# A change to a kernel

A Trainium2 kernel in Tile for eight cores. Each change is traced through the code before it is run; then its result is given, and at the end why.

## The inputs

From the reference program:

~~~python
kernel_name = 'mk_macaron_d1_jaxref_r4_7d5bcb'
_drawn_inputs = setup_float32
def setup_float32(seed: int=0):
    np.random.seed(seed)
    _w = jnp.asarray
    def _L0_attn_setup():
        import jax, jax.numpy as jnp
        import numpy as np
        LOCAL_RADIUS = 127
        TOKENS_PER_BLOCK = 16
        NEG = -1000000000.0
        def _concat_3_blocks(x):
            p = jnp.pad(x, [(0, 0), (1, 1), (0, 0), (0, 0), (0, 0)])
            return jnp.concatenate([p[:, :-2], p[:, 1:-1], p[:, 2:]], axis=2)
        def _softmax_with_extra_logit(x, axis=-1):
            m = jnp.maximum(jax.lax.stop_gradient(x.max(axis, keepdims=True)), 0)
            unnorm = jnp.exp(x - m)
            denom = unnorm.sum(axis, keepdims=True) + jnp.exp(-m)
            return unnorm / denom
        key = jax.random.key(0)
        ks = jax.random.split(key, 5)
        B, L, D, H, dh = (2, 1024, 256, 16, 64)
        return {'x': jax.random.normal(ks[0], (B, L, D), jnp.float32), 'Wq': jax.random.normal(ks[1], (D, H, dh), jnp.float32) * 0.02, 'Wk': jax.random.normal(ks[2], (D, H, dh), jnp.float32) * 0.02, 'Wv': jax.random.normal(ks[3], (D, H, dh), jnp.float32) * 0.02, 'Wo': jax.random.normal(ks[4], (H, dh, D), jnp.float32) * 0.02}
    _L0_attn_in = _L0_attn_setup()
    def _L0_ffn_setup():
        import jax, jax.numpy as jnp
        import numpy as np
        EPS = 1e-08
        def _ternary_linear(x, w):
            alpha = jnp.mean(jnp.abs(w))
            w_t = jnp.sign(w) * (jnp.abs(w) > 0.5 * alpha).astype(w.dtype)
            w_q = w + jax.lax.stop_gradient(w_t - w)
            d = x.shape[-1]
            rms = jnp.sqrt(jnp.sum(x * x, axis=-1, keepdims=True)) / jnp.sqrt(jnp.asarray(d, x.dtype))
            x_norm = x / (rms + EPS)
            return jnp.einsum('bsd,fd->bsf', x_norm, w_q)
        key = jax.random.key(0)
        k1, k2, k3 = jax.random.split(key, 3)
        d_model, d_ff = (256, 1024)
        B, S = (4, 1024)
        x = jax.random.normal(k1, (B, S, d_model), dtype=jnp.float32)
        w_up = jax.random.normal(k2, (d_ff, d_model), dtype=jnp.float32) * 0.02
        w_down = jax.random.normal(k3, (d_model, d_ff), dtype=jnp.float32) * 0.02
        return {'x': x, 'w_up': w_up, 'w_down': w_down}
    _L0_ffn_in = _L0_ffn_setup()
    _d = {'L0_attn_x': _L0_attn_in['x'], 'L0_attn_Wq': _L0_attn_in['Wq'], 'L0_attn_Wk': _L0_attn_in['Wk'], 'L0_attn_Wv': _L0_attn_in['Wv'], 'L0_attn_Wo': _L0_attn_in['Wo'], 'L0_ffn_w_up': _L0_ffn_in['w_up'], 'L0_ffn_w_down': _L0_ffn_in['w_down']}
    _x0 = _d['L0_attn_x']
    _d['L0_attn_x'] = jax.random.normal(jax.random.fold_in(jax.random.key(0), 1), (4, 2048, 256), dtype=_x0.dtype)
    del _x0
    return _d
def setup_float32(seed=0):
    import zlib
    import numpy as np
    out = dict(_drawn_inputs(seed))
    spreads = {}
    factors = {'L0_attn_Wq': 2.959, 'L0_attn_Wk': 3.139}
    for name, (base, spread) in spreads.items():
        noise = np.random.default_rng([zlib.crc32(name.encode()), seed]).standard_normal(out[name].shape)
        drawn = base * np.exp(spread * noise) if base else spread * noise
        out[name] = jnp.asarray(drawn.astype(out[name].dtype))
    for name, factor in factors.items():
        out[name] = (out[name] * factor).astype(out[name].dtype)
    return out
def setup_inputs():
    return {k: jnp.asarray(v).astype(jnp.bfloat16) for k, v in setup_float32(0).items()}
~~~

## The kernel

This version passes the check below. Lines that stand in the diff are not repeated here, as marked.

~~~python
from contextlib import ExitStack
import concourse.bass as bass
from concourse import mybir
from concourse.libnrt import PhysicalAddress, get_dma_mask_from_physical, logical_to_physical_core_id
BF = mybir.dt.bfloat16
F32 = mybir.dt.float32
ALU = mybir.AluOpType
AF = mybir.ActivationFunctionType
# ... lines 9 to 14 stand in the diff
D = 256
NB = 8
T = NB * P
H = 16
DH = 64
NP = H // 2
F = 1024
NF = F // P
HV = DH + 1
LN_EPS = 1e-5
RMS_EPS = 1e-8
ARMS = 512
NBIG = 3
NQK = 4
NPRE = 3
NWARM = 12
NPC = 4
def input_shard_spec():
    return {"L0_attn_x": (("core_a", "core_b"), "hbm", None)}
def _peer(arm, rank):
    base = arm.logical - arm.logical % 8
    phys = logical_to_physical_core_id(base + rank, arm.node_id_4 & 1)
    pa = PhysicalAddress.from_phys(phys)
    return pa, get_dma_mask_from_physical(arm.pa.phys, phys)
def _bits(mask):
    return [e for e in range(16) if mask >> e & 1]
def _mask(bits):
    return sum(1 << e for e in bits)
def kernel(tc, ins, outs):
    nc = tc.nc
    out = outs[0][:]
    x_in, wq_in, wk_in = ins["L0_attn_x"][:], ins["L0_attn_Wq"][:], ins["L0_attn_Wk"][:]
    wv_in, wo_in = ins["L0_attn_Wv"][:], ins["L0_attn_Wo"][:]
    wu_in, wd_in = ins["L0_ffn_w_up"][:], ins["L0_ffn_w_down"][:]
    V, S, G, PE, SY = nc.vector, nc.scalar, nc.gpsimd, nc.tensor, nc.sync
    with ExitStack() as es:
        sb = es.enter_context(tc.sbuf_pool(name="sb", bufs=1))
        wk2 = es.enter_context(tc.sbuf_pool(name="wk2", bufs=2))
        wk3 = es.enter_context(tc.sbuf_pool(name="wk3", bufs=6))
        psb = es.enter_context(tc.psum_pool(name="psb", bufs=NBIG))
        psm = es.enter_context(tc.psum_pool(name="psm", bufs=8 - 2 * NBIG))
        def big():
            return psb.tile([P, 2, 512], F32, name="big", tag="big")
        def mm(dt=F32):
            return psm.tile([P, 512 if dt == F32 else 1024], dt, name="mm", tag="mm")
        ld_cm = tc.sbuf_pool(name="ld", bufs=1)
        ld = ld_cm.__enter__()
        wu_raw = ld.tile([P, NF, D], BF, name="wu_raw")
        x_sb = sb.tile([P, NB, D], BF, name="x_sb")
        wd_raw = ld.tile([P, 2, F], BF, name="wd_raw")
        wq = sb.tile([P, 2, F], BF, name="wq")
        wk = sb.tile([P, 2, F], BF, name="wk")
        wv = sb.tile([P, 2, F], BF, name="wv")
        wo = sb.tile([P, NP, D], BF, name="wo")
# ... lines 69 to 77 stand in the diff
        SY.dma_start(out=wk[:], in_=wk_in.rearrange("(c p) h k -> p c (h k)", p=P))
# ... lines 79 to 84 stand in the diff
        eps = sb.tile([P, 2], F32, name="eps")
# ... lines 86 to 96 stand in the diff
        G.affine_select(out=grp[:], in_=ones_b[:, 0:8], pattern=[[-16, 8]], compare_op=ALU.is_ge, fill=0.0, base=0, channel_multiplier=1)
        G.affine_select(out=grp[:], in_=grp[:], pattern=[[16, 8]], compare_op=ALU.is_ge, fill=0.0, base=15, channel_multiplier=-1)
        par = sb.tile([P, 2], F32, name="par")
# ... lines 100 to 176 stand in the diff
                self.r2 = [None, None]
            def up(self, c, fp):
                ps = big()
                for j in range(2):
# ... lines 181 to 190 stand in the diff
            def ssq(self, c):
                ps = mm()
# ... lines 193 to 207 stand in the diff
                    i = b0 % 4 + j
# ... lines 209 to 278 stand in the diff
        vt = at.tile([P, NB + 2, H, HV], BF, name="vt")
        G.memset(vt[:, :, :, DH:HV], 1.0)
        ext = sb.tile([P, 2, 2 * P], BF, name="ext")
        qTs = [at.tile([P, T], BF, name="qT", tag=f"qT{p % NQK}") for p in range(NP)]
# ... lines 283 to 337 stand in the diff
            me = arm.logical % 8
            pa, mask = _peer(arm, me ^ 1)
            en = _bits(mask)
            cc.remote_dma_fused([
                bass.RemoteDMATransfer(dma_engine_mask=_mask(en[0:8]), srcs=[edge[:, 1 - me % 2, :, :]],
                                       dsts=[bass.Dst(rh[:], rid=pa.rid, pnc=pa.pnc, write_sem=recv.sem)], alu_op=bass.HOSTGEN_ALU_COPY),
# ... lines 344 to 368 stand in the diff
                for j in range(2):
                    PE.matmul(ss[:, j, ci * P:(ci + 1) * P], lhsT=kTs[p][j * DH:(j + 1) * DH, kb * P:(kb + 1) * P],
# ... lines 371 to 382 stand in the diff
            for i in range(2):
                b = b0 + i
                pt = pts.pop((p, b))
                for j in range(2):
                    o = (i * 2 + j) * HV
                    for ci, kb in enumerate(blks[b]):
                        PE.matmul(pv[:, o:o + HV], lhsT=pt[:, j, ci, :], rhs=vt[:, kb, 2 * p + j, :], start=ci == 0, stop=ci == 3)
            pv4 = pv[:, 0:4 * HV].rearrange("p (b j k) -> p b j k", b=2, j=2)
            rc = rec[:, p, b0:b0 + 2, :]
            V.tensor_scalar(out=rc, in0=pv4[:, :, :, DH], scalar1=1.0, scalar2=None, op0=ALU.add)
# ... lines 393 to 404 stand in the diff
                for p in range(ps0, ps1):
                    PE.matmul(pb[i // 2][:, i % 2, 0:D], lhsT=yT[:, p, b * P:(b + 1) * P], rhs=wo[:, p, :], start=p == 0, stop=p == NP - 1)
        def resid(pb, c):
            for h in range(2):
                b = 4 * c + 2 * h
# ... lines 410 to 462 stand in the diff
            for arm in tc.SwitchCoreId([POOL, SP], n=ARMS):
                me = arm.logical % 8
                if me != 0:
                    pa, mask = _peer(arm, 0)
                    cc.remote_dma(rb[:, me - 1, bs, :], ob[:, bs, :], remote_sem=cc.sems[k], pid=pa.pnc, routing_id=pa.rid, dma_engine_mask=mask)
                else:
                    SY.dma_start(out=orow[:, 0, bs, :], in_=ob[:, bs, :])
# ... lines 470 to 490 stand in the diff
~~~

## The check

Each version is built for the chip and then run in the instruction-level simulator with its race detector on. The run must end, and the outputs must be finite and agree with the reference within bounds. A version can fail by a data race, a semaphore race, a deadlock, NaN or inf, wrong values, a read of memory that it has not written, or a refusal by the build. The simulator fills memory that was never written with NaN and refuses most reads of bytes that still belong to an earlier tile. Tile gives a tile its slot at its first write; tiles of one tag take their slots in the order in which the code first writes them, while other ready work may be reordered; a deadlock over slots is found when the kernel is built. The race detector takes semaphore waits and drains, with what follows from them, as order. Queue order serves between TensorE's matmuls and transposes, except in the row-tile case below; on another engine it does not order a compute instruction's write after an earlier compute instruction's read, whatever the distance. It also counts as data races, when nothing orders them, two engines on one PSUM bank and 32-partition quadrant, reads included; two matmuls from different row tiles of one tiling mode into one bank and quadrant; and two Pool instructions in which different Q7 cores both read or both write the same 16 partitions, the cores being counted from each operand's start partition. A wait on an engine's compute instruction covers its earlier compute instructions. Most reads of SBUF or PSUM bytes last written under another tensor's name are refused, padding included.

## Change 1, to the kernel above

~~~diff
--- before.py
+++ after.py
@@ -9,6 +9,8 @@
 POOL = mybir.EngineType.Pool
 SP = mybir.EngineType.SP
 PEE = mybir.EngineType.PE
+ACT = mybir.EngineType.Activation
+DVE = mybir.EngineType.DVE
 I32 = mybir.dt.int32
 GROUPS = [list(range(8))]
 P = 128
@@ -69,9 +71,9 @@
         xr = x_in.flatten_outer_dims().rearrange("(n p) d -> p n d", p=P)
         wur = wu_in.rearrange("(c p) d -> p c d", p=P)
         SY.dma_start(out=x_sb[:, 0:4, :], in_=xr[:, 0:4, :])
+        SY.dma_start(out=x_sb[:, 4:8, :], in_=xr[:, 4:8, :])
         SY.dma_start(out=wu_raw[:, 0:4, :], in_=wur[:, 0:4, :])
         SY.dma_start(out=wu_raw[:, 4:8, :], in_=wur[:, 4:8, :])
-        SY.dma_start(out=x_sb[:, 4:8, :], in_=xr[:, 4:8, :])
         SY.dma_start(out=wd_raw[:], in_=wd_in.rearrange("(c p) f -> p c f", p=P))
         SY.dma_start(out=wv[:], in_=wv_in.rearrange("(c p) h k -> p c (h k)", p=P))
         SY.dma_start(out=wq[:], in_=wq_in.rearrange("(c p) h k -> p c (h k)", p=P))
@@ -79,6 +81,8 @@
         SY.dma_start(out=wo[:], in_=wo_in.rearrange("(c h) k d -> (h k) c d", h=2))
         ones_b = sb.tile([P, P], BF, name="ones_b")
         V.memset(ones_b[:], 1.0)
+        zero = sb.tile([P, 512], BF, name="zero")
+        V.memset(zero[:], 0.0)
         pw = sb.tile([P, 12], F32, name="pw")
         V.memset(pw[:, 0:8], 0.5)
         V.memset(pw[:, 8:12], -0.5)
@@ -86,11 +90,8 @@
         V.memset(eps[:, 0:1], 0.0)
         V.memset(eps[:, 1:2], LN_EPS)
         warm = sb.tile([P, 1], F32, name="warm")
-        S.activation(out=warm[:], in_=pw[:, 0:1], func=AF.Sqrt)
         ones_f = sb.tile([P, P], F32, name="ones_f")
         V.memset(ones_f[:], 0.5 / (F * D))
-        zero = sb.tile([P, 512], BF, name="zero")
-        V.memset(zero[:], 0.0)
         ident = sb.tile([P, P], BF, name="ident")
         G.affine_select(out=ident[:], in_=ones_b[:], pattern=[[-1, P]], compare_op=ALU.is_equal, fill=0.0, base=0, channel_multiplier=1)
         grp = sb.tile([P, 8], BF, name="grp")
@@ -100,77 +101,54 @@
         for arm in tc.SwitchCoreId([POOL], n=ARMS):
             G.memset(par[:, 0:1], float(arm.logical % 2))
             G.memset(par[:, 1:2], float(1 - arm.logical % 2))
-        masks = sb.tile([P, 3, 2, P], BF, name="masks")
-        G.affine_select(out=masks[:, 0, 0, :], in_=ones_b[:], pattern=[[-1, P]], compare_op=ALU.is_gt, fill=0.0, base=0, channel_multiplier=1)
-        G.affine_select(out=masks[:, 0, 1, :], in_=ones_b[:], pattern=[[1, P]], compare_op=ALU.is_gt, fill=0.0, base=0, channel_multiplier=-1)
-        G.tensor_copy(out=masks[:, 1, :, :], in_=masks[:, 0, :, :])
-        G.tensor_copy(out=masks[:, 2, :, :], in_=masks[:, 0, :, :])
-        G.tensor_scalar(out=masks[:, 1, 0, :], in0=masks[:, 0, 0, :], scalar1=par[:, 0:1], scalar2=None, op0=ALU.mult)
-        G.tensor_scalar(out=masks[:, 2, 1, :], in0=masks[:, 0, 1, :], scalar1=par[:, 1:2], scalar2=None, op0=ALU.mult)
         rb = sb.tile([P, 7, NB, D], BF, name="rb")
-        order = es.enter_context(tc.manual_schedule(engines={PEE}))
+        es.enter_context(tc.manual_schedule(engines={PEE, ACT, DVE}))
         hot = psb.tile([P, 512], F32, name="hot", tag="big")
         def warmup(n):
             for _ in range(n):
                 PE.matmul(hot[:], lhsT=zero[:, 0:P], rhs=zero[:], start=True, stop=True)
-        warmup(NWARM)
-        wuT = sb.tile([P, 2, F], BF, name="wuT")
-        wdT = sb.tile([P, NF, D], BF, name="wdT")
-        junk = ld.tile([P, 2048], BF, name="junk")
-        def abs_sum(raw, ws, i, n):
-            flat = raw[:].rearrange("p a b -> p (a b)")
-            S.activation(out=junk[:, 0:n], in_=flat[:, i * n:(i + 1) * n], func=AF.Abs, accum_out=ws[:, i:i + 1])
-        def threshold(ws, tname):
-            ps = mm()
-            k = ws.shape[-1]
-            for i in range(k):
-                PE.matmul(ps[:, 0:1], lhsT=ones_f[:], rhs=ws[:, i:i + 1], start=i == 0, stop=i == k - 1)
-            th = sb.tile([P, 2], F32, name="th_" + tname)
-            V.tensor_copy(out=th[:, 0:1], in_=ps[:, 0:1])
-            V.tensor_scalar(out=th[:, 1:2], in0=ps[:, 0:1], scalar1=-1.0, scalar2=None, op0=ALU.mult)
-            return th
-        def ternary(raw, dst, th):
-            n = raw.shape[-1]
-            high = wk3.tile([P, n], BF, name="high", tag=f"high{n}", bufs=2)
-            low = wk3.tile([P, n], BF, name="low", tag=f"low{n}", bufs=2)
-            V.tensor_scalar(out=high[:], in0=raw, scalar1=th[:, 0:1], scalar2=None, op0=ALU.is_gt)
-            V.tensor_scalar(out=low[:], in0=raw, scalar1=th[:, 1:2], scalar2=None, op0=ALU.is_lt)
-            V.tensor_tensor(out=dst, in0=high[:], in1=low[:], op=ALU.subtract)
-        def ln_norm(src, c, mode, xn, act_sqrt=False):
-            st = wk2.tile([P, 4, 6], F32, name="bst", tag="bst")
-            mv = wk2.tile([P, 4, 2], F32, name="bmv", tag="bmv")
-            r = wk2.tile([P, 4, 4], F32, name="brs", tag="brs")
-            for i in range(4):
-                V.bn_stats(out=st[:, i, :], in_=src[:, 4 * c + i, :])
-            for i in range(4):
-                V.bn_aggr(out=mv[:, i, :], in_=st[:, i, :])
-            if act_sqrt:
+        class Norm:
+            def __init__(self, src, c, xn):
+                self.src, self.c, self.xn = src, c, xn
+                self.st = wk2.tile([P, 4, 6], F32, name="bst", tag="bst")
+                self.mv = wk2.tile([P, 4, 2], F32, name="bmv", tag="bmv")
+                self.r = wk2.tile([P, 4, 4], F32, name="brs", tag="brs")
+            def stats(self, i0, i1):
+                for i in range(i0, i1):
+                    V.bn_stats(out=self.st[:, i, :], in_=self.src[:, 4 * self.c + i, :])
+            def aggr(self, i0=0, i1=4):
+                for i in range(i0, i1):
+                    V.bn_aggr(out=self.mv[:, i, :], in_=self.st[:, i, :])
+            def act_roots(self):
                 for k in range(2):
-                    S.activation(out=r[:, k, :], in_=mv[:, :, 1], func=AF.Sqrt, bias=eps[:, k:k + 1])
+                    S.activation(out=self.r[:, k, :], in_=self.mv[:, :, 1], func=AF.Sqrt, bias=eps[:, k:k + 1])
+            def pool_roots(self):
+                r = self.r
+                V.tensor_scalar(out=r[:, 1, :], in0=self.mv[:, :, 1], scalar1=LN_EPS, scalar2=None, op0=ALU.add)
+                V.tensor_copy(out=r[:, 0, :], in_=self.mv[:, :, 1])
+                G.tensor_tensor(out=r[:, 0:2, :], in0=r[:, 0:2, :], in1=pw[:, 0:8].rearrange("p (a b) -> p a b", a=2), op=ALU.pow)
+            def ffn_scale(self):
+                r = self.r
                 V.scalar_tensor_tensor(out=r[:, 2, :], in0=r[:, 1, :], scalar=RMS_EPS, in1=r[:, 0, :], op0=ALU.mult, op1=ALU.add)
                 V.reciprocal(out=r[:, 3, :], in_=r[:, 2, :])
-            elif mode == "ffn":
-                V.tensor_scalar(out=r[:, 1, :], in0=mv[:, :, 1], scalar1=LN_EPS, scalar2=None, op0=ALU.add)
-                V.tensor_copy(out=r[:, 0, :], in_=mv[:, :, 1])
-                G.tensor_tensor(out=r[:, 0:2, :], in0=r[:, 0:2, :], in1=pw[:, 0:8].rearrange("p (a b) -> p a b", a=2), op=ALU.pow)
-                V.scalar_tensor_tensor(out=r[:, 2, :], in0=r[:, 1, :], scalar=RMS_EPS, in1=r[:, 0, :], op0=ALU.mult, op1=ALU.add)
-                V.reciprocal(out=r[:, 3, :], in_=r[:, 2, :])
-            else:
-                V.tensor_scalar(out=r[:, 1, :], in0=mv[:, :, 1], scalar1=LN_EPS, scalar2=None, op0=ALU.add)
-                G.tensor_tensor(out=r[:, 3, :], in0=r[:, 1, :], in1=pw[:, 8:12], op=ALU.pow)
-            for i in range(4):
-                V.tensor_scalar(out=xn[:, i, :], in0=src[:, 4 * c + i, :], scalar1=mv[:, i, 0:1], scalar2=r[:, 3, i:i + 1], op0=ALU.subtract, op1=ALU.mult)
-        def ln_T(xn, dstT, c, e0, e1):
+            def ln_scale(self):
+                V.tensor_scalar(out=self.r[:, 1, :], in0=self.mv[:, :, 1], scalar1=LN_EPS, scalar2=None, op0=ALU.add)
+                G.tensor_tensor(out=self.r[:, 3, :], in0=self.r[:, 1, :], in1=pw[:, 8:12], op=ALU.pow)
+            def apply(self, blocks, eng=None):
+                for i in blocks:
+                    (eng or V).tensor_scalar(out=self.xn[:, i, :], in0=self.src[:, 4 * self.c + i, :], scalar1=self.mv[:, i, 0:1], scalar2=self.r[:, 3, i:i + 1], op0=ALU.subtract, op1=ALU.mult)
+        def norm_T(xn):
             ps = mm(BF)
-            for i in range(4):
-                for d in range(2):
+            for d in range(2):
+                for i in range(4):
                     PE.transpose(ps[:, d * 512 + i * P: d * 512 + (i + 1) * P], xn[:, i, d * P:(d + 1) * P], ident[:])
-            dst, src = dstT[:, :, c * 512:(c + 1) * 512], ps[:].rearrange("p (d t) -> p d t", d=2)
-            e0(out=dst[:, 0, :], in_=src[:, 0, :])
-            e1(out=dst[:, 1, :], in_=src[:, 1, :])
+            return ps
+        def norm_evac(ps, dstT, c, e0, e1):
+            for d, e in enumerate((e0, e1)):
+                e(out=dstT[:, d, c * 512:(c + 1) * 512], in_=ps[:, d * 512:(d + 1) * 512])
+        VC, SC = V.tensor_copy, S.copy
         class Ffn:
-            def __init__(self, pool, src, xT, dst, act_sq):
-                self.act_sq = act_sq
+            def __init__(self, pool, src, xT, dst):
                 self.src, self.xT, self.dst = src, xT, dst
                 self.hT = [pool.tile([P, NF, 512], BF, name=f"hT{c}") for c in range(2)]
                 self.h2 = [pool.tile([P, NF, 512], BF, name=f"h2{c}") for c in range(2)]
@@ -181,10 +159,12 @@
                     f = 2 * fp + j
                     for d in range(2):
                         PE.matmul(ps[:, j, :], lhsT=wuT[:, d, f * P:(f + 1) * P], rhs=self.xT[:, d, c * 512:(c + 1) * 512], start=d == 0, stop=d == 1)
-                h = self.hT[c][:, 2 * fp:2 * fp + 2, :]
-                S.activation(out=h, in_=ps[:], func=AF.Gelu)
-                h2 = self.h2[c][:, 2 * fp:2 * fp + 2, :]
-                if self.act_sq(c, fp):
+                return ps
+            def gelu(self, c, fp, ps):
+                S.activation(out=self.hT[c][:, 2 * fp:2 * fp + 2, :], in_=ps[:], func=AF.Gelu)
+            def sq(self, c, fp, act=False):
+                h, h2 = self.hT[c][:, 2 * fp:2 * fp + 2, :], self.h2[c][:, 2 * fp:2 * fp + 2, :]
+                if act:
                     S.activation(out=h2, in_=h, func=AF.Square)
                 else:
                     V.tensor_tensor(out=h2, in0=h, in1=h, op=ALU.mult)
@@ -193,15 +173,16 @@
                 for i in range(4):
                     for f in range(NF):
                         PE.matmul(ps[:, i:i + 1], lhsT=self.h2[c][:, f, i * P:(i + 1) * P], rhs=ones_b[:, 0:1], start=f == 0, stop=f == NF - 1)
-                r2 = wk2.tile([P, 2, 4], F32, name="r2", tag="r2")
+                return ps
+            def r2a(self, c, ps):
+                r2 = self.r2[c] = wk2.tile([P, 2, 4], F32, name="r2", tag="r2")
                 V.tensor_scalar(out=r2[:, 0, :], in0=ps[:, 0:4], scalar1=4.0 / F, scalar2=None, op0=ALU.mult)
                 G.tensor_tensor(out=r2[:, 0, :], in0=r2[:, 0, :], in1=pw[:, 0:4], op=ALU.pow)
+            def r2b(self, c):
+                r2 = self.r2[c]
                 V.tensor_scalar(out=r2[:, 0, :], in0=r2[:, 0, :], scalar1=2 * RMS_EPS, scalar2=None, op0=ALU.add)
                 V.reciprocal(out=r2[:, 1, :], in_=r2[:, 0, :])
-                self.r2[c] = r2
             def down(self, b0):
-                self.down_out(b0, self.down_mm(b0))
-            def down_mm(self, b0):
                 c = b0 // 4
                 ps = big()
                 for j in range(2):
@@ -209,70 +190,162 @@
                     for f in range(NF):
                         PE.matmul(ps[:, j, 0:D], lhsT=self.hT[c][:, f, i * P:(i + 1) * P], rhs=wdT[:, f, :], start=f == 0, stop=f == NF - 1)
                 return ps
-            def down_out(self, b0, ps):
+            def out(self, b0, ps):
                 c = b0 // 4
                 for j in range(2):
                     i = b0 % 4 + j
                     V.scalar_tensor_tensor(out=self.dst[:, b0 + j, :], in0=ps[:, j, 0:D], scalar=self.r2[c][:, 1, i:i + 1], in1=self.src[:, b0 + j, :], op0=ALU.mult, op1=ALU.add)
-        x1 = sb.tile([P, NB, D], F32, name="x1")
-        xnT = wk2.tile([P, 2, T], BF, name="xnT", tag="xT")
-        xn = wk2.tile([P, NB, D], BF, name="xn", tag="xn")
+        wuT = sb.tile([P, 2, F], BF, name="wuT")
+        wdT = sb.tile([P, NF, D], BF, name="wdT")
+        junk = ld.tile([P, 1024], BF, name="junk")
         tu = ld.tile([P, NF, D], BF, name="tu")
         td = ld.tile([P, 2, F], BF, name="td")
         ws_u = sb.tile([P, 2], F32, name="ws_u")
-        ws_d = sb.tile([P, 1], F32, name="ws_d")
-        abs_sum(wu_raw, ws_u, 0, 1024)
-        ln_norm(x_sb, 0, "ffn", xn[:, 0:4, :], act_sqrt=True)
-        abs_sum(wu_raw, ws_u, 1, 1024)
-        th_u = threshold(ws_u, "u")
-        f1 = Ffn(ld, x_sb, xnT, x1, lambda c, fp: c == 0 and fp < 2)
+        ws_d = sb.tile([P, 2], F32, name="ws_d")
+        x1 = sb.tile([P, NB, D], F32, name="x1")
+        x2 = sb.tile([P, NB, D], F32, name="x2")
+        xnT = wk2.tile([P, 2, T], BF, name="xnT", tag="xT")
+        xn = wk2.tile([P, NB, D], BF, name="xn", tag="xn")
+        def abs_sum(raw, ws, i):
+            flat = raw[:].rearrange("p a b -> p (a b)")
+            S.activation(out=junk[:], in_=flat[:, i * 1024:(i + 1) * 1024], func=AF.Abs, accum_out=ws[:, i:i + 1])
+        def threshold_mm(ws):
+            ps = mm()
+            for i in range(2):
+                PE.matmul(ps[:, 0:1], lhsT=ones_f[:], rhs=ws[:, i:i + 1], start=i == 0, stop=i == 1)
+            return ps
+        def threshold(ps, tname):
+            th = sb.tile([P, 2], F32, name="th_" + tname)
+            V.tensor_copy(out=th[:, 0:1], in_=ps[:, 0:1])
+            V.tensor_scalar(out=th[:, 1:2], in0=ps[:, 0:1], scalar1=-1.0, scalar2=None, op0=ALU.mult)
+            return th
+        def compare(raw, th):
+            n = raw.shape[-1]
+            high = wk3.tile([P, n], BF, name="high", tag=f"high{n}", bufs=2)
+            low = wk3.tile([P, n], BF, name="low", tag=f"low{n}", bufs=2)
+            V.tensor_scalar(out=high[:], in0=raw, scalar1=th[:, 0:1], scalar2=None, op0=ALU.is_gt)
+            V.tensor_scalar(out=low[:], in0=raw, scalar1=th[:, 1:2], scalar2=None, op0=ALU.is_lt)
+            return high, low
+        def combine(dst, hl):
+            V.tensor_tensor(out=dst, in0=hl[0][:], in1=hl[1][:], op=ALU.subtract)
+        def wu_slice(t, q):
+            return t[:, 2 * q:2 * q + 2, :].rearrange("p a b -> p (a b)")
         def wu_T(q):
-            ternary(wu_raw[:, 2 * q:2 * q + 2, :].rearrange("p a b -> p (a b)"), tu[:, 2 * q:2 * q + 2, :].rearrange("p a b -> p (a b)"), th_u)
             ps = mm(BF)
             for d in range(2):
                 for i in range(2):
                     PE.transpose(ps[:, d * 256 + i * P:d * 256 + (i + 1) * P], tu[:, 2 * q + i, d * P:(d + 1) * P], ident[:])
-            S.copy(out=wuT[:, :, 256 * q:256 * q + 256], in_=ps[:, 0:512].rearrange("p (d f) -> p d f", d=2))
+            return ps
+        def wu_evac(q, ps, eng):
+            eng(out=wuT[:, :, 256 * q:256 * q + 256], in_=ps[:, 0:512].rearrange("p (d f) -> p d f", d=2))
         def wd_T(q, eng):
             ps = mm(BF)
             for f in range(4):
                 for d in range(2):
                     PE.transpose(ps[:, f * D + d * P:f * D + (d + 1) * P], td[:, d, (4 * q + f) * P:(4 * q + f + 1) * P], ident[:])
             eng(out=wdT[:, 4 * q:4 * q + 4, :], in_=ps[:].rearrange("p (f d) -> p f d", f=4))
-        ln_T(xn[:, 0:4, :], xnT, 0, V.tensor_copy, S.copy)
+        f1 = Ffn(ld, x_sb, xnT, x1)
+        S.activation(out=warm[:], in_=pw[:, 0:1], func=AF.Sqrt)
+        warmup(NWARM)
+        n0, n1 = Norm(x_sb, 0, xn[:, 0:4, :]), Norm(x_sb, 1, xn[:, 4:8, :])
+        n0.stats(0, 4)
+        n0.aggr()
+        n0.act_roots()
+        abs_sum(wu_raw, ws_u, 0)
+        n1.stats(0, 2)
+        n0.ffn_scale()
+        n0.apply((2, 3), G)
+        n0.apply((0, 1))
+        n1.stats(2, 4)
+        n1.aggr()
+        abs_sum(wu_raw, ws_u, 1)
+        n1.act_roots()
+        pt0 = norm_T(n0.xn)
+        pth = threshold_mm(ws_u)
+        th_u = threshold(pth, "u")
+        norm_evac(pt0, xnT, 0, SC, SC)
         warmup(2)
-        wu_T(0)
-        warmup(1)
-        wu_T(1)
-        f1.up(0, 0)
-        ln_norm(x_sb, 1, "ffn", xn[:, 4:8, :], act_sqrt=True)
-        abs_sum(wd_raw, ws_d, 0, 2048)
-        wu_T(2)
-        f1.up(0, 1)
-        wu_T(3)
-        f1.up(0, 2)
-        th_d = threshold(ws_d, "d")
+        hl = compare(wu_slice(wu_raw, 0), th_u)
+        combine(wu_slice(tu, 0), hl)
+        pq = wu_T(0)
+        wu_evac(0, pq, SC)
+        S.activation(out=warm[:], in_=n1.r[:, 1, 0:1], func=AF.Gelu)
+        hl = compare(wu_slice(wu_raw, 1), th_u)
+        combine(wu_slice(tu, 1), hl)
+        pq1 = wu_T(1)
+        u = f1.up(0, 0)
+        hl = compare(wu_slice(wu_raw, 2), th_u)
+        wu_evac(1, pq1, VC)
+        combine(wu_slice(tu, 2), hl)
+        pq2 = wu_T(2)
+        f1.gelu(0, 0, u)
+        u = f1.up(0, 1)
+        abs_sum(wd_raw, ws_d, 0)
+        hl = compare(wu_slice(wu_raw, 3), th_u)
+        wu_evac(2, pq2, VC)
+        combine(wu_slice(tu, 3), hl)
+        pq3 = wu_T(3)
+        f1.gelu(0, 1, u)
+        u = f1.up(0, 2)
+        abs_sum(wd_raw, ws_d, 1)
+        n1.ffn_scale()
+        n1.apply((2, 3), G)
+        n1.apply((0, 1))
+        wu_evac(3, pq3, VC)
+        f1.gelu(0, 2, u)
+        u = f1.up(0, 3)
+        f1.gelu(0, 3, u)
+        pt1 = norm_T(n1.xn)
+        pth = threshold_mm(ws_d)
+        norm_evac(pt1, xnT, 1, VC, VC)
+        th_d = threshold(pth, "d")
+        hls = [compare(wd_raw[:, d, :], th_d) for d in range(2)]
         for d in range(2):
-            ternary(wd_raw[:, d, :], td[:, d, :], th_d)
-        f1.up(0, 3)
-        ln_T(xn[:, 4:8, :], xnT, 1, V.tensor_copy, V.tensor_copy)
-        f1.up(1, 0)
-        f1.up(1, 1)
-        wd_T(0, S.copy)
-        wd_T(1, V.tensor_copy)
-        f1.up(1, 2)
-        f1.up(1, 3)
+            combine(td[:, d, :], hls[d])
+        for fp in range(2):
+            u = f1.up(1, fp)
+            f1.gelu(1, fp, u)
+        f1.sq(0, 0, act=True)
+        wd_T(0, VC)
+        wd_T(1, SC)
+        for fp in range(2, 4):
+            u = f1.up(1, fp)
+            f1.gelu(1, fp, u)
+        f1.sq(0, 1)
+        f1.sq(0, 2)
+        f1.sq(0, 3)
         xa = wk2.tile([P, NB, D], BF, name="xa", tag="xn")
         xaT = wk2.tile([P, 2, T], BF, name="xaT", tag="xT")
-        f1.ssq(0)
-        f1.down(0)
-        f1.down(2)
-        ln_norm(x1, 0, "ln", xa[:, 0:4, :])
-        late = f1.down_mm(4)
-        f1.ssq(1)
-        f1.down_out(4, late)
-        f1.down(6)
-        ln_norm(x1, 1, "ln", xa[:, 4:8, :])
+        n0, n1 = Norm(x1, 0, xa[:, 0:4, :]), Norm(x1, 1, xa[:, 4:8, :])
+        d0 = f1.down(0)
+        q0 = f1.ssq(0)
+        f1.r2a(0, q0)
+        f1.sq(1, 0)
+        f1.sq(1, 1)
+        f1.r2b(0)
+        f1.out(0, d0)
+        d2 = f1.down(2)
+        n0.stats(0, 2)
+        f1.out(2, d2)
+        n0.stats(2, 4)
+        n0.aggr()
+        n0.ln_scale()
+        d4 = f1.down(4)
+        f1.sq(1, 2)
+        f1.sq(1, 3)
+        q1 = f1.ssq(1)
+        n0.apply(range(4))
+        f1.r2a(1, q1)
+        d6 = f1.down(6)
+        f1.r2b(1)
+        f1.out(4, d4)
+        n1.stats(0, 2)
+        f1.out(6, d6)
+        n1.stats(2, 4)
+        n1.aggr()
+        n1.ln_scale()
+        n1.apply(range(4))
+        S.activation(out=warm[:], in_=x1[:, 7, 0:1], func=AF.Exp, scale=0.0)
         ld_cm.__exit__(None, None, None)
         at_cm = tc.sbuf_pool(name="at", bufs=1, reuse_waits="tile")
         at = at_cm.__enter__()
@@ -283,55 +356,55 @@
         kTs = [at.tile([P, T + 2 * P], BF, name="kT", tag=f"kT{p % NQK}") for p in range(NP)]
         def tokens(d, b):
             return xaT[:, d, b * P:(b + 1) * P] if b < NB else ext[:, d, (b - NB) * P:(b - NB + 1) * P]
-        def vproj(b):
+        def vproj(b, eng=None):
             ps = big()
             for hh in range(2):
                 for d in range(2):
                     PE.matmul(ps[:, hh, :], lhsT=tokens(d, b), rhs=wv[:, d, hh * 512:(hh + 1) * 512], start=d == 0, stop=d == 1)
-            S.copy(out=vt[:, b, :, 0:DH], in_=ps[:].rearrange("p a (h k) -> p (a h) k", h=8))
+            (eng or SC)(out=vt[:, b, :, 0:DH], in_=ps[:].rearrange("p a (h k) -> p (a h) k", h=8))
         def vproj_half(b, hh):
             ps = mm()
             for d in range(2):
                 PE.matmul(ps[:], lhsT=tokens(d, b), rhs=wv[:, d, hh * 512:(hh + 1) * 512], start=d == 0, stop=d == 1)
-            V.tensor_copy(out=vt[:, b, hh * 8:(hh + 1) * 8, 0:DH], in_=ps[:].rearrange("p (h k) -> p h k", h=8))
-        def qkproj(p, c, which, ps=None, eng=None):
+            VC(out=vt[:, b, hh * 8:(hh + 1) * 8, 0:DH], in_=ps[:].rearrange("p (h k) -> p h k", h=8))
+        def qkproj(p, c, which):
             w, dst = ((wq, qTs[p]), (wk, kTs[p]))[which]
-            ps = mm()[:] if ps is None else ps
-            eng = eng or V.tensor_copy
+            ps = mm()
             if c < 2:
                 for d in range(2):
-                    PE.matmul(ps, lhsT=w[:, d, p * P:(p + 1) * P], rhs=xaT[:, d, c * 512:(c + 1) * 512], start=d == 0, stop=d == 1)
-                eng(out=dst[:, c * 512:(c + 1) * 512], in_=ps)
+                    PE.matmul(ps[:], lhsT=w[:, d, p * P:(p + 1) * P], rhs=xaT[:, d, c * 512:(c + 1) * 512], start=d == 0, stop=d == 1)
+                VC(out=dst[:, c * 512:(c + 1) * 512], in_=ps[:])
             else:
                 for d in range(2):
                     PE.matmul(ps[:, 0:2 * P], lhsT=wk[:, d, p * P:(p + 1) * P], rhs=ext[:, d, :], start=d == 0, stop=d == 1)
-                eng(out=dst[:, T:T + 2 * P], in_=ps[:, 0:2 * P])
+                VC(out=dst[:, T:T + 2 * P], in_=ps[:, 0:2 * P])
         def qk_wide(p, c):
             ps = big()
             for which, w in enumerate((wq, wk)):
                 for d in range(2):
                     PE.matmul(ps[:, which, :], lhsT=w[:, d, p * P:(p + 1) * P], rhs=xaT[:, d, c * 512:(c + 1) * 512], start=d == 0, stop=d == 1)
-            V.tensor_copy(out=qTs[p][:, c * 512:(c + 1) * 512], in_=ps[:, 0, :])
-            S.copy(out=kTs[p][:, c * 512:(c + 1) * 512], in_=ps[:, 1, :])
+            VC(out=qTs[p][:, c * 512:(c + 1) * 512], in_=ps[:, 0, :])
+            SC(out=kTs[p][:, c * 512:(c + 1) * 512], in_=ps[:, 1, :])
         edge = sb.tile([P, 2, 2, P], BF, name="edge")
         gown = sb.tile([P, 2, 64], BF, name="gown")
         rh = sb.tile([P, 2, P], BF, name="rh")
         rg = sb.tile([P, 2, 64], BF, name="rg")
-        psg = [None]
-        def sums(c):
+        def sums(psg, c):
             for b in range(4 * c, 4 * c + 4):
                 for d in range(2):
-                    PE.matmul(psg[0][:, d * 64 + b * 8: d * 64 + b * 8 + 8], lhsT=xa[:, b, d * P:(d + 1) * P], rhs=grp[:], start=True, stop=True)
-        ln_T(xa[:, 0:4, :], xaT, 0, S.copy, S.copy)
+                    PE.matmul(psg[:, d * 64 + b * 8: d * 64 + b * 8 + 8], lhsT=xa[:, b, d * P:(d + 1) * P], rhs=grp[:], start=True, stop=True)
+        pt = norm_T(n0.xn)
+        norm_evac(pt, xaT, 0, SC, SC)
         G.tensor_copy(out=edge[:, 0, :, :], in_=xaT[:, :, 0:P])
-        psg[0] = mm()
-        sums(0)
+        psg = mm()
+        sums(psg, 0)
         for b in range(4):
             vproj(b)
-        ln_T(xa[:, 4:8, :], xaT, 1, V.tensor_copy, S.copy)
+        pt = norm_T(n1.xn)
+        norm_evac(pt, xaT, 1, VC, SC)
         G.tensor_copy(out=edge[:, 1, :, :], in_=xaT[:, :, T - P:T])
-        sums(1)
-        V.tensor_copy(out=gown[:], in_=psg[0][:, 0:128].rearrange("p (d g) -> p d g", d=2))
+        sums(psg, 1)
+        VC(out=gown[:], in_=psg[:, 0:128].rearrange("p (d g) -> p d g", d=2))
         cc = es.enter_context(tc.collective(replica_groups=GROUPS, shared_outs=[rh[:], rg[:], rb[:]], sems=NPC + 1))
         recv = cc.sems[NPC]
         for arm in tc.SwitchCoreId([POOL], n=ARMS):
@@ -344,25 +417,26 @@
                 bass.RemoteDMATransfer(dma_engine_mask=_mask(en[8:16]), srcs=[gown[:]],
                                        dsts=[bass.Dst(rg[:], rid=pa.rid, pnc=pa.pnc, write_sem=recv.sem)], alu_op=bass.HOSTGEN_ALU_COPY),
             ])
-        for p in range(NPRE):
+        for p in range(2):
             for c in range(2):
                 qk_wide(p, c)
         cc.wait_inc(recv, 16, acquire=[rh[:], rg[:]])
-        V.tensor_copy(out=ext[:, :, 0:P], in_=rh[:])
-        V.tensor_copy(out=ext[:, :, P:P + 64], in_=gown[:])
-        V.tensor_copy(out=ext[:, :, P + 64:2 * P], in_=rg[:])
-        S.activation(out=warm[:], in_=pw[:, 0:1], func=AF.Exp)
+        VC(out=ext[:, :, 0:P], in_=rh[:])
+        VC(out=ext[:, :, P:P + 64], in_=gown[:])
+        VC(out=ext[:, :, P + 64:2 * P], in_=rg[:])
+        for p in range(2, NPRE):
+            for c in range(2):
+                qk_wide(p, c)
         for p in range(NPRE):
             qkproj(p, 2, 1)
-        for b in (8, 9, 4):
-            vproj(b)
+        vproj(8)
+        vproj(9)
+        vproj(4)
         yns = [at.tile([P, NB, P], BF, name="yn", tag=f"yn{p % 2}") for p in range(NP)]
         yT = at.tile([P, NP, T], BF, name="yT")
         rec = sb.tile([P, NP, NB, 2], F32, name="rec")
         blks = [[b - 1 if b > 0 else NB, b + 1 if b < NB - 1 else NB, b, NB + 1] for b in range(NB)]
         pts = {}
-        def variant(b):
-            return 1 if b == 0 else (2 if b == NB - 1 else 0)
         def scores(p, b):
             ss = big()
             for ci, kb in enumerate(blks[b]):
@@ -371,12 +445,11 @@
                               rhs=qTs[p][j * DH:(j + 1) * DH, b * P:(b + 1) * P], start=True, stop=True)
             pt = wk3.tile([P, 2, 4, P], BF, name="pt", tag="pt")
             S.activation(out=pt[:].rearrange("p j c q -> p j (c q)"), in_=ss[:], func=AF.Exp, scale=0.125)
-            if 0 < b < NB - 1:
-                G.affine_select(out=pt[:, :, 0, :], in_=pt[:, :, 0, :], pattern=[[0, 2], [-1, P]], compare_op=ALU.is_gt, fill=0.0, base=0, channel_multiplier=1)
-                G.affine_select(out=pt[:, :, 1, :], in_=pt[:, :, 1, :], pattern=[[0, 2], [1, P]], compare_op=ALU.is_gt, fill=0.0, base=0, channel_multiplier=-1)
-            else:
-                V.tensor_tensor(out=pt[:, :, 0:2, :].rearrange("p j c q -> p j (c q)"), in0=pt[:, :, 0:2, :].rearrange("p j c q -> p j (c q)"),
-                                in1=masks[:, variant(b), :, :].rearrange("p c q -> p (c q)").unsqueeze(1).to_broadcast([P, 2, 2 * P]), op=ALU.mult)
+            G.affine_select(out=pt[:, :, 0, :], in_=pt[:, :, 0, :], pattern=[[0, 2], [-1, P]], compare_op=ALU.is_gt, fill=0.0, base=0, channel_multiplier=1)
+            G.affine_select(out=pt[:, :, 1, :], in_=pt[:, :, 1, :], pattern=[[0, 2], [1, P]], compare_op=ALU.is_gt, fill=0.0, base=0, channel_multiplier=-1)
+            if b in (0, NB - 1):
+                e = 0 if b == 0 else 1
+                G.tensor_scalar(out=pt[:, :, e, :], in0=pt[:, :, e, :], scalar1=par[:, e:e + 1], scalar2=None, op0=ALU.mult)
             pts[p, b] = pt
         def weigh(p, b0):
             pv = mm()
@@ -393,12 +466,11 @@
             V.reciprocal(out=rc, in_=rc)
             V.tensor_tensor(out=yns[p][:, b0:b0 + 2, :].rearrange("p b (j k) -> p b j k", j=2), in0=pv4[:, :, :, 0:DH],
                             in1=rc.unsqueeze(3).to_broadcast([P, 2, 2, DH]), op=ALU.mult)
-        def ytrans(p, c0, n, eng=None):
+        def ytrans(p, c0, n, eng):
             ps = mm(BF)
             for i in range(n):
                 PE.transpose(ps[:, i * P:(i + 1) * P], yns[p][:, c0 + i, :], ident[:])
-            (eng or V.tensor_copy)(out=yT[:, p, c0 * P:(c0 + n) * P], in_=ps[:, 0:n * P])
-        x2 = sb.tile([P, NB, D], F32, name="x2")
+            eng(out=yT[:, p, c0 * P:(c0 + n) * P], in_=ps[:, 0:n * P])
         def wo_part(pb, c, ps0, ps1):
             for i in range(4):
                 b = 4 * c + i
@@ -410,53 +482,54 @@
                 V.tensor_tensor(out=x2[:, b:b + 2, :], in0=pb[h][:, :, 0:D], in1=x1[:, b:b + 2, :], op=ALU.add)
         xf = wk2.tile([P, NB, D], BF, name="xf", tag="xn")
         xfT = wk2.tile([P, 2, T], BF, name="xfT", tag="xT")
+        n0, n1 = Norm(x2, 0, xf[:, 0:4, :]), Norm(x2, 1, xf[:, 4:8, :])
         steps = [(p, b) for p in range(NP) for b in range(0, NB, 2)]
         fill = {n: [] for n in range(len(steps))}
-        for n, vbs in enumerate(((5,), (6,), (7,))):
-            for vb in vbs:
-                for hh in range(2):
-                    fill[n].append(lambda vb=vb, hh=hh: vproj_half(vb, hh))
-        for p in range(NP - 1):
-            fill[4 * p + 6].append(lambda p=p: ytrans(p, 0, NB))
-        n = 5
+        for n, vb in enumerate((5, 6, 7)):
+            for hh in range(2):
+                fill[n].append(lambda vb=vb, hh=hh: vproj_half(vb, hh))
+        n = 4
         for p in range(NPRE, NP):
-            for c, w in ((0, 0), (0, 1), (1, 1), (1, 0)):
-                if n in (14, 22):
+            for c, w in ((0, 0), (0, 1), (2, 1), (1, 1), (1, 0)):
+                if n % 4 == 2 and n > 12:
                     n += 1
                 fill[n].append(lambda p=p, c=c, w=w: qkproj(p, c, w))
-                if (c, w) == (0, 1):
-                    fill[n].append(lambda p=p: qkproj(p, 2, 1))
-                n += 1
+                if c != 2 or n < 12:
+                    n += 1
+        for p in range(NP - 1):
+            fill[4 * p + 6].append(lambda p=p: ytrans(p, 0, NB, VC))
         for i in range(2):
             scores(0, i)
         for n, (p, b) in enumerate(steps):
             if n + 1 < len(steps):
                 for i in range(2):
                     scores(steps[n + 1][0], steps[n + 1][1] + i)
-            k = b // 2
             for task in fill[n][0:1]:
                 task()
-            if p == NP - 1 and k == 3:
-                po = [big(), big()]
-                wo_part(po, 0, 0, NP - 1)
+            if n == len(steps) - 1:
+                po0 = [big(), big()]
+                wo_part(po0, 0, 0, NP - 1)
             if n > 0:
                 weigh(*steps[n - 1])
             for task in fill[n][1:]:
                 task()
-        ytrans(NP - 1, 0, 4, S.copy)
+        ytrans(NP - 1, 0, 4, SC)
         weigh(*steps[-1])
-        wo_part(po, 0, NP - 1, NP)
-        resid(po, 0)
-        ln_norm(x2, 0, "ffn", xf[:, 0:4, :], act_sqrt=True)
-        po = [big(), big()]
-        wo_part(po, 1, 0, NP - 1)
-        ytrans(NP - 1, 4, 4, S.copy)
-        wo_part(po, 1, NP - 1, NP)
-        resid(po, 1)
+        wo_part(po0, 0, NP - 1, NP)
+        resid(po0, 0)
+        n0.stats(0, 4)
+        n0.aggr()
+        n0.act_roots()
+        n0.ffn_scale()
+        n0.apply(range(4))
+        po1 = [big(), big()]
+        wo_part(po1, 1, 0, NP - 1)
+        ytrans(NP - 1, 4, 4, SC)
+        wo_part(po1, 1, NP - 1, NP)
         at_cm.__exit__(None, None, None)
         hp = es.enter_context(tc.sbuf_pool(name="hp", bufs=1, reuse_waits="tile"))
         ob = x_sb
-        f2 = Ffn(hp, x2, xfT, ob, lambda c, fp: c == 0 and fp % 2 == 0)
+        f2 = Ffn(hp, x2, xfT, ob)
         need = sum(len(_bits(get_dma_mask_from_physical(logical_to_physical_core_id(r, 0), logical_to_physical_core_id(0, 0)))) for r in range(1, 8))
         orow = out.flatten_outer_dims().rearrange("(r n p) d -> p r n d", p=P, n=NB)
         def emit_out(k, bs):
@@ -470,21 +543,46 @@
                     cc.wait_inc(cc.sems[k], need, acquire=[rb[:, :, bs, :]])
                     for i in range(bs.start, bs.stop):
                         SY.dma_start(out=orow[:, 1:8, i, :], in_=rb[:, :, i, :])
-        ln_T(xf[:, 0:4, :], xfT, 0, S.copy, S.copy)
+        resid(po1, 1)
+        n1.stats(0, 4)
+        n1.aggr()
+        n1.pool_roots()
+        pt = norm_T(n0.xn)
+        norm_evac(pt, xfT, 0, SC, SC)
+        us = [f2.up(0, 0), f2.up(0, 1)]
+        f2.gelu(0, 0, us[0])
+        f2.gelu(0, 1, us[1])
+        f2.sq(0, 0, act=True)
+        f2.sq(0, 1)
+        n1.ffn_scale()
+        n1.apply(range(4))
+        for fp in (2, 3):
+            u = f2.up(0, fp)
+            f2.gelu(0, fp, u)
+        f2.sq(0, 2)
+        f2.sq(0, 3)
+        d0 = f2.down(0)
+        q0 = f2.ssq(0)
+        pt = norm_T(n1.xn)
+        norm_evac(pt, xfT, 1, VC, SC)
+        f2.r2a(0, q0)
         for fp in range(4):
-            f2.up(0, fp)
-        ln_norm(x2, 1, "ffn", xf[:, 4:8, :])
-        early = f2.down_mm(0)
-        f2.ssq(0)
-        f2.down_out(0, early)
-        emit_out(0, slice(0, 2))
-        ln_T(xf[:, 4:8, :], xfT, 1, V.tensor_copy, S.copy)
-        for fp in range(4):
-            f2.up(1, fp)
-        f2.down(2)
+            u = f2.up(1, fp)
+            f2.gelu(1, fp, u)
+            if fp == 0:
+                f2.r2b(0)
+                f2.out(0, d0)
+                emit_out(0, slice(0, 2))
+            f2.sq(1, fp)
+        d2 = f2.down(2)
+        f2.out(2, d2)
         emit_out(1, slice(2, 4))
-        f2.ssq(1)
-        f2.down(4)
+        d4 = f2.down(4)
+        q1 = f2.ssq(1)
+        f2.r2a(1, q1)
+        d6 = f2.down(6)
+        f2.r2b(1)
+        f2.out(4, d4)
         emit_out(2, slice(4, 6))
-        f2.down(6)
+        f2.out(6, d6)
         emit_out(3, slice(6, 8))
~~~

### Trace

1. The hunks, in the diff's order:
 - Constants ACT and DVE are added.
 - The `x_sb[:, 4:8, :]` load moves forward; `zero` is made earlier; the `warm` Sqrt moves.
 - `masks` (1536 bytes a partition) and `variant` go; `par` stays.
 - `manual_schedule` now covers PE, ACT and DVE.
 - `ln_norm` becomes class `Norm` (tags bst, bmv, brs, two slots each) and `ln_T` becomes `norm_T` plus `norm_evac`.
 - `Ffn` is split into up/gelu/sq/ssq/r2a/r2b/down/out.
 - `junk` shrinks to 1024 and `ws_d` becomes [P, 2]. `x2` is created earlier.
 - First FFN: the order of work is rewritten by hand.
 - Projections: `qk_wide` for p = 2 moves behind the `ext` copies.
 - Scores: edge masking goes to Pool with `par`.
 - Attention loop: the `fill` table for `qkproj` is rebuilt with start n = 4 and new skips.
 - Tail: second FFN and output order are rewritten.

2. Slots with three in-order engines. A tile is safe when the last access of the tile one ring earlier stands before its first write in the code. Tag `big` has 3 slots: hot, u(0,0), u(0,1), then u(0,2) takes hot's slot (last used by `warmup(2)`), and u(0,3) takes u(0,0)'s, after `f1.gelu(0, 0, u)`. Tag `mm` has 8 - 6 = 2 slots: pt0, pth, pq, pq1, pq2, pq3, pt1, pth. Before pq's first write stands pt0's last read, in `norm_evac(pt0, xnT, 0, SC, SC)`; before pq1's stands pth's, in `threshold`; before pq2's stands pq's, in `wu_evac(0, pq, SC)`; before pq3's stands pq1's, in `wu_evac(1, pq1, VC)`. Every release precedes, so no cycle arises here.

3. Does `up(0, fp)` read `wuT` columns that are written? `up` reads columns 256·fp to 256·fp + 255. `wu_evac(0..2)` precede up(0,0), up(0,1), up(0,2), and `wu_evac(3, pq3, VC)` precedes up(0,3). Columns are present each time.

4. First FFN end: d0, d2, d4 fill the three `big` slots and d6 needs d0, read by `f1.out(0, d0)` earlier. q0 is read by `r2a(0, q0)`. `ws_d` halves are both written by two `abs_sum` calls before `threshold_mm(ws_d)`, which adds both. The 1024-wide `high`/`low` tags hold two pairs at once, matching bufs=2. The Exp warm reads `x1[:, 7, 0:1]`, written by `out(6)`, with scale 0.0. Nothing fails.

5. Could two engines read one PSUM bank at once, as in `norm_evac(pt, xaT, 1, VC, SC)`? Both halves of a BF `mm` tile share one 2 KiB bank. Tile serialises same-bank accesses of two engines within a tensor, so the ACT copy waits for the DVE copy.

6. Masking without `masks`: both affine selects now run for every b, then block 0 multiplies e = 0 by `par[:, 0:1]` and block 7 multiplies e = 1 by `par[:, 1:2]`. These equal the old variants 1 and 2. All Pool operands are in SBUF and start at partition 0.

7. The pt ring: `pt` has 6 slots. Iteration n writes pair n + 1 while pairs n - 1 and n are live; pair n - 2 was weighed in iteration n - 1. Six suffice.

8. Do the `qkproj` fills land before the scores that read them? Iteration n begins with `scores(steps[n + 1][0], ...)`, and only then runs `fill[n]`. `steps[4p]` is (p, 0), so the first scores of head pair p are emitted at the start of iteration 4p - 1. All of kT's columns T to T + 255, and q and k of c = 0, must come from fills of 4p - 2 or earlier: `blks[0]` is [8, 1, 0, 9], and blocks 8 and 9 are those columns.

9. Running the counter from n = 4 with `if n % 4 == 2 and n > 12: n += 1` and `if c != 2 or n < 12: n += 1`, in order (0,0), (0,1), (2,1), (1,1), (1,0):
 - p = 3: 4, 5, 6, 7, 8. First scores at 11. In time.
 - p = 4: 9, 10, 11, 12, 13. First scores at 15. In time.
 - p = 5: 14 is skipped, so 15, 16, 17, 17, then 18 is skipped: 19. First scores at 19 need only c = 0 and c = 2; q of c = 1 is first read by step 22, emitted at 21. In time.
 - p = 6: 20, 21, then 22 is skipped: 23 for (2,1), 23 for (1,1), 24 for (1,0). First scores at 23.
 - p = 7: 25, then 26 is skipped: (0,1) at 27, (2,1) at 28, (1,1) at 28, (1,0) at 29. First scores at 27.

10. p = 6: iteration 23 first emits `scores(6, 0)`, whose matmuls read `kTs[6][..., kb * P:(kb + 1) * P]` for kb = 8 and 9, columns 1024 to 1279. Their only writer is `VC(out=dst[:, T:T + 2 * P], ...)` in `qkproj(6, 2, 1)`, a task of `fill[23]`, run after the scores. The tile kT6 got its slot at iteration 21 through (0,1); that slot (tag kT2) carried `kTs[2]`, so those columns hold an earlier tile's bytes. PE follows the written order under `manual_schedule`, so nothing can move the projection forward.

11. Could another line write these columns for p = 6? `for p in range(NPRE): qkproj(p, 2, 1)` covers p = 0 to 2 only, and `qk_wide` writes columns below T. No. For p = 7 the case is worse: `scores(7, 0)` at iteration 27 reads `kTs[7]` before any write at all, since its first, (0,1), is in `fill[27]`.

12. Was this true before? The removed loop started at 5, skipped only 14 and 22, and put the c = 2 task in the same step as (0,1). It gave p = 6 the steps 18 to 21 and p = 7 the steps 23 to 26, all ahead of 23 and 27. The shift comes with the change.

13. The rest, briefly: last iteration `po0` takes two `big` slots whose Exp reads are already issued; `wo_part` for p up to 6 follows `ytrans(6)` at 30. In the second FFN, d0, four u tiles and d2 rotate with each release earlier. `pool_roots` writes both rows before the Pool pow. No other fault appears.

14. Weighing: the premature reads of `kTs[6]` and `kTs[7]` are certain on every schedule, since the order is fixed in the code. Nothing else found competes. The forecast is a refused read of bytes not yet written in their tile. The wholly unwritten `kTs[7]` might make the build stop instead, yet the cause is the same read before write.

Verdict before the run: it reads memory that it has not written, or goes out of bounds (chance of passing: 4 in 100).

### Result

The version read memory that it had not written, or went out of bounds.

~~~text
concourse.bass_interp.WorkerFailure: Worker process crashed during simulation: 1 (exit code 1), 2 (exit code 1), 3 (exit code 1), 4 (exit code 1), 5 (exit code 1), 6 (exit code 1), 7 (exit code 1), 8 (exit code 1)
Worker 1 raised RuntimeError: Attempt to read data for sbuf tensor kT_1623 (id: 84) accessed memory that's potentially conflicting with
- kT_1619 (line 356, id: 80)
(The other workers' errors are in this exception's `raised`, and on stderr.)
~~~

## Trying a fix

Step 10 found this. kT_1623 (id: 84) is likely `kTs[6]`, read for blocks 8 and 9; kT_1619 (id: 80), four tiles earlier, is likely `kTs[2]`, whose bytes remain. Step 11's `kTs[7]` shares the late counter. Letting c = 2 never advance it repairs both pairs.

~~~diff
--- before.py
+++ after.py
@@ -495,5 +495,5 @@
                     n += 1
                 fill[n].append(lambda p=p, c=c, w=w: qkproj(p, c, w))
-                if c != 2 or n < 12:
+                if c != 2:
                     n += 1
         for p in range(NP - 1):
~~~

The c = 2 tasks now land at 6, 10, 15, 20 and 25, against limits 10, 14, 18, 22 and 26. K of c = 1 shares those steps; q of c = 1 lands at 7, 11, 16, 21 and 27, the last within 28. Old kT and qT slots are read out by then, and each `mm` tile is evacuated in its own task. A second fault hidden in the rewritten tail is the main risk, though its slot order recounts cleanly. Chance of passing: 85 in 100.

The patched version passed the check.

The run confirms that the order of the fills cures the fault: every `qkproj` task now precedes its first reader, `kTs[7]` included. No order is added. Given up is the change's own step for c = 2 of p = 3 and 4, now shared with k of c = 1; every `qkproj` task after c = 2 of p = 3 moves one to three steps earlier. Which head pairs the message meant stays likely only. The patched version was not run on a chip.

## Why change 1 failed

Iteration n emits `scores(steps[n + 1][0], ...)` before `fill[n]`, so c = 2 of head pair p must be in `fill[4p - 2]` or earlier. That follows from the written loop. The refusal of bytes that still belong to an earlier tile comes from the check's text.

Before the change these lines were protected by putting c = 2 in the step of (0, 1), at 19 for p = 6 and 24 for p = 7. On a chip, `manual_schedule` keeps this written order for PE, so stale keys would give wrong scores (not run).

The trace in hindsight. Steps 8, 10 and 11 decided it, and they hold; a recount of steps 9 and 12 gives the same numbers.

Step 14 left open whether the build might stop first on `kTs[7]`; the failure came during simulation instead.

Step 11 stops at the first early read of p = 7. Two more follow from step 9's numbers: k of c = 1 is in `fill[28]` though iteration 28 reads it first, and q of c = 1 is in `fill[29]` though iteration 29 reads it first. In the patched version k of c = 0 is in `fill[24]`, c = 2 and k of c = 1 in `fill[25]`, and q of c = 1 in `fill[27]`.

To carry over. When a counter deals tasks into the iterations of a software-pipelined loop, run it to the last item and compare each producer's iteration with the earliest consumer's, counting that the consumer is emitted before that iteration's tasks.
